# A change to a kernel

A Trainium2 kernel in Tile for eight cores. Each change is traced through the code before it is run; then its result is given, and at the end why.

## The inputs

From the reference program:

~~~python
kernel_name = 'mk_xattn_seq_d1_seqx_r2_51e4e8'
~~~

The reference program's inputs, by name, type and shape, before any split over the cores:

~~~text
x: bfloat16 [4, 2048, 640]
ctx_768: bfloat16 [4, 154, 384]
L0_xattn_Wq: bfloat16 [640, 640]
L0_xattn_Wk: bfloat16 [384, 640]
L0_xattn_Wv: bfloat16 [384, 640]
L0_xattn_Wq_ca: bfloat16 [4, 640]
L0_xattn_Wk_ca: bfloat16 [384, 640]
L0_xattn_Wv_ca: bfloat16 [384, 640]
L0_xattn_Wout: bfloat16 [640, 640]
L0_xattn_b_out: bfloat16 [640]
~~~

## The kernel

This version passes the check below.

~~~python
import ml_dtypes
import numpy as np
from concourse import mybir, bass
from concourse.libnrt import PhysicalAddress, get_dma_mask_from_physical, logical_to_physical_core_id
BATCH = ("core_a", "core_b")
F32 = mybir.dt.float32
BF = mybir.dt.bfloat16
ALU = mybir.AluOpType
AX = mybir.AxisListType
ACTF = mybir.ActivationFunctionType
H, NH, D, SK, CAD, S = 640, 8, 80, 150, 384, 2048
SC = float(1.0 / np.sqrt(80.0))
CQ = 193
PAIRS = [(j, h) for j in range(5) for h in range(NH) if max(128 * j, D * h) < min(128 * j + 128, D * h + D)]
JH = [[h for (jj, h) in PAIRS if jj == j] for j in range(5)]
JOFF = [PAIRS.index((j, JH[j][0])) for j in range(5)]
def input_shard_spec():
    return {"x": (BATCH, None, None), "ctx_768": (BATCH, None, None)}
def _consts():
    p = np.arange(128)
    m = np.zeros((128, 5, 8), np.float32)
    for j in range(5):
        for h in range(8):
            v = 128 * j + p - D * h
            m[:, j, h] = (v >= 0) & (v < D)
    mask2 = np.stack([((p // 4) % 8) == h for h in range(8)], 1).astype(np.float32)
    sel = np.zeros((128, 128), np.float32)
    for t in range(4):
        sel[t] = (p % 4) == t
    cb = np.concatenate([np.eye(128, dtype=np.float32), sel, m.reshape(128, 40), mask2], 1).astype(ml_dtypes.bfloat16)
    idx = np.linspace(0, CAD - 1, S).astype(np.int64)
    e = np.zeros((2, 98, 1024), np.float32)
    for half in range(2):
        for t in range(1024):
            w = t // 512
            c = idx[1024 * half + t] - 191 * half - 95 * w
            e[half, c, t] = 1.0
    return cb, e.astype(ml_dtypes.bfloat16)
def kernel(tc, ins, outs):
    nc = tc.nc
    out = outs[0]
    x, ctx = ins["x"], ins["ctx_768"]
    W = {k: ins["L0_xattn_" + k][:] if k == "b_out" else ins["L0_xattn_" + k][:, :] for k in ("Wq", "Wk", "Wv", "Wq_ca", "Wk_ca", "Wv_ca", "Wout", "b_out")}
    cb, e = _consts()
    grp = np.repeat(np.eye(32, dtype=np.float32), 4, axis=0)
    id_d = nc.inline_tensor(np.concatenate([np.eye(128, dtype=np.float32), grp], 1), name="const_i")
    cb_d = nc.inline_tensor(cb, name="const_b")
    e_d = nc.inline_tensor(e, name="const_e")
    pid = nc.sync.partition_id()
    half = nc.sync.snap(pid % 2)
    big = tc.sbuf_pool(name="big", bufs=1)
    work = tc.sbuf_pool(name="work", bufs=2)
    psA = tc.psum_pool(name="psA", bufs=2)
    psB = tc.psum_pool(name="psB", bufs=3)
    psU = tc.psum_pool(name="psU", bufs=1)
    with big as bp, work as wp, psA as pa, psB as pb, psU as pu:
        T = lambda shape, dt, name: bp.tile(shape, dt, name=name)
        NT = 8
        y = [T([128, H], BF, f"y{i}") for i in range(NT)]
        EN = mybir.EngineType
        early = tc.sbuf_pool(name="early", bufs=1)
        ep = early.__enter__()
        T2 = lambda shape, dt, name: ep.tile(shape, dt, name=name)
        ctx1 = T2([128, CAD], BF, "ctx1")
        ctx2 = T2([26, CAD], BF, "ctx2")
        can = T2([4, CAD], BF, "can")
        wqca = T2([4, H], BF, "wqca")
        cbt = T([128, cb.shape[1]], BF, "cbt")
        et = T([98, 1024], BF, "et")
        xT = T2([128, 5, 1024], BF, "xT")
        wq = T2([128, 5, H], BF, "wq")
        wqT = T2([128, 5, H], BF, "wqT")
        wk = T2([128, 3, 320], BF, "wk")
        wv = T2([128, 3, 320], BF, "wv")
        wkca = T2([128, 3, H], BF, "wkca")
        wvca = T2([128, 3, 320], BF, "wvca")
        wo = T([128, 5, H], BF, "wo")
        xb = T([128, NT, H], BF, "xb")
        bb = T([128, H], BF, "bb")
        wz = T2([128, 512], BF, "wz")
        mine, far = half * 320, 320 - half * 320
        def wload(t, w):
            nc.sync.dma_start(out=t[:], in_=w.rearrange("(k p) f -> p k f", p=128))
        def wcols(t, w, c0, n0=0):
            nc.sync.dma_start(out=t[:, :, n0:n0 + 320], in_=w[:, bass.ds(c0, 320)].rearrange("(k p) f -> p k f", p=128))
        tok0 = [half * 1024, half * 1024 + 512]
        def xtload(g):
            nc.sync.dma_start_transpose(out=xT[:, :, 512 * g:512 * g + 512], in_=x[0, bass.ds(tok0[g], 512), :])
        manual = tc.manual_schedule(engines={EN.PE, EN.Activation, EN.DVE, EN.Pool, EN.SP})
        manual.__enter__()
        idf_t = T([128, 160], F32, "idf")
        idf = idf_t[:, 0:128]
        nc.scalar.dma_start(out=cbt[:], in_=cb_d[:, :])
        nc.scalar.dma_start(out=wqca[:], in_=W["Wq_ca"])
        nc.scalar.dma_start(out=can[:], in_=ctx[0, 150:154, :])
        xtload(0)
        nc.scalar.dma_start(out=ctx1[:], in_=ctx[0, 0:128, :])
        nc.scalar.dma_start(out=ctx2[:], in_=ctx[0, 128:154, :])
        wcols(wq, W["Wq"], mine)
        wcols(wq, W["Wq"], far, 320)
        halfv = nc.vector.snap(nc.vector.partition_id() % 2)
        xtload(1)
        nc.sync.dma_start_transpose(out=wqT[:], in_=W["Wq"])
        wload(wkca, W["Wk_ca"])
        wcols(wk, W["Wk"], mine)
        wcols(wvca, W["Wv_ca"], mine)
        wcols(wv, W["Wv"], mine)
        nc.sync.dma_start(out=et[:], in_=e_d[bass.ds(half, 1), :, :].squeeze(0))
        nc.sync.dma_start(out=idf_t[:], in_=id_d[:, :])
        mask1 = cbt[:, 256:296].rearrange("p (j h) -> p j h", h=8)
        mask2 = cbt[:, 296:304]
        idb = cbt[:, 0:128]
        sel = cbt[0:4, 128:256]
        bank = lambda dt=F32, nm="pb": pb.tile([128, 512 if dt == F32 else 1024], dt, name="pb")
        nc.vector.memset(wz[:], 0.0)
        dummy = wp.tile([128, 1], F32, name="dummy")
        nc.scalar.activation(dummy[:], wz[:, 0:1], ACTF.Exp)
        encT = T2([128, 3, 288], BF, "encT")
        caT = T2([128, 3, 160], BF, "caT")
        xbt = T2([128, 16, 8, 32], BF, "xbt")
        vz = T([128, 10, 160], BF, "vz")
        pp = [T([128, 8, 160], BF, f"pp{i}") for i in range(2)]
        nc.gpsimd.memset(encT[:, :, 144:160], 0.0)
        nc.gpsimd.memset(caT[:], 0.0)
        nc.gpsimd.memset(xbt[:, 0:8], 0.0)
        nc.gpsimd.memset(xbt[:, 0:8, :, 24:25], 1.0)
        nc.gpsimd.memset(vz[:, 0:5], 0.0)
        for t in pp:
            nc.gpsimd.memset(t[:, :, 150:160], 0.0)
        ps = bank()
        for i in range(5):
            nc.tensor.matmul(ps[:], wz[:, 0:128], wz[:], start=True, stop=True)
        ps = bank(BF)
        for j in range(5):
            nc.tensor.transpose(ps[:, 4 * j:4 * j + 4], wqca[:, 128 * j:128 * j + 128], idb[0:4, 0:4])
        wbd = T2([128, 5, 8, 4], BF, "wbd")
        nc.vector.tensor_tensor(
            wbd[:], ps[:, 0:20].rearrange("p (j t) -> p j t", t=4).unsqueeze(2).to_broadcast([128, 5, 8, 4]),
            mask1.unsqueeze(3).to_broadcast([128, 5, 8, 4]), ALU.mult)
        ps = bank()
        nc.tensor.matmul(ps[:, 0:CAD], sel, can[:], start=True, stop=True)
        psca = ps
        cabd = T2([128, 8, CQ], BF, "cabd")
        def cabuild(h0, h1):
            nc.vector.tensor_tensor(
                cabd[:, h0:h1], psca[:, bass.ds(halfv * 191, CQ)].unsqueeze(1).to_broadcast([128, h1 - h0, CQ]),
                mask2[:, h0:h1].unsqueeze(2).to_broadcast([128, h1 - h0, CQ]), ALU.mult)
        cabd2 = cabd[:].rearrange("p h c -> p (h c)")
        mu = T([128, 1], F32, "mu")
        fence = T([128, 2], BF, "fence")
        kp = T([128, 4, 128], BF, "kp")
        kraw = T2([128, 2, 128], F32, "kraw")
        kfar = T2([128, 2, 128], F32, "kfar")
        qT = T([128, 5, 1024], BF, "qT")
        pca = {}
        def enctr():
            ps = bank(BF)
            ps3 = ps[:, 0:480].rearrange("p (k c) -> p k c", c=160)
            for k in range(3):
                nc.tensor.transpose(ps3[:, k, 0:128], ctx1[:, 128 * k:128 * k + 128], idb)
                nc.tensor.transpose(ps3[:, k, 128:154], ctx2[:, 128 * k:128 * k + 128], idb[0:26, 0:26])
            nc.vector.tensor_copy(encT[:, :, 0:150], ps3[:, :, 0:150])
            nc.vector.tensor_copy(caT[:, :, 150:154], ps3[:, :, 150:154])
            nc.vector.tensor_copy(encT[:, :, 160:288], encT[:, :, 0:128])
        def kprime(g):
            ps = bank()
            for k in range(5):
                for q in range(4):
                    nc.tensor.matmul(ps[32 * q:32 * q + 32, 0:128], wbd[:, k].rearrange("p h t -> p (h t)"),
                                     xT[:, k, 512 * g + 128 * q:512 * g + 128 * q + 128],
                                     start=(k == 0), stop=(k == 4), skip_group_check=True)
            if g == 0:
                for k in range(5):
                    for q in range(4):
                        nc.tensor.matmul(ps[32 * q:32 * q + 32, 128:129], wbd[:, k].rearrange("p h t -> p (h t)"),
                                         xT[:, k, 0:1], start=False, stop=(k == 4), skip_group_check=True)
                nc.vector.tensor_scalar(kp[:, g, :], ps[:, 0:128], ps[:, 128:129], SC, op0=ALU.subtract, op1=ALU.mult)
                nc.vector.tensor_copy(mu[:], ps[:, 128:129])
            else:
                nc.vector.tensor_scalar(kp[:, g, :], ps[:, 0:128], mu[:], SC, op0=ALU.subtract, op1=ALU.mult)
            nc.vector.tensor_copy(kraw[:, g, :], ps[:, 0:128])
        def kprime_far():
            nc.vector.tensor_scalar(kp[:, 2:4, :], kfar[:], mu[:], SC, op0=ALU.subtract, op1=ALU.mult)
        def quad(g, hp):
            if hp == 0:
                pca[g] = ep.tile([128, 4, 8 * CQ], BF, name="pca", bufs=3)
            t = pca[g]
            ss = [pa.tile([128, 2, 512], F32, name="s") for _ in range(2)]
            for q in range(4):
                nc.tensor.matmul(ss[q // 2][:, q % 2, 0:2 * CQ], kp[32 * q:32 * q + 32, g, :],
                                 cabd2[32 * q:32 * q + 32, 2 * CQ * hp:2 * CQ * hp + 2 * CQ], start=True, stop=True)
            for a in range(2):
                nc.scalar.activation(t[:, 2 * a:2 * a + 2, 2 * CQ * hp:2 * CQ * hp + 2 * CQ], ss[a][:, :, 0:2 * CQ], ACTF.Exp)
        held = {}
        def qproj(g, m, eng=None, k0=0, k1=5):
            if k0 == 0:
                held[g, m] = bank()
            ps = held[g, m]
            for k in range(k0, k1):
                nc.tensor.matmul(ps[:], wq[:, k, 128 * m:128 * m + 128], xT[:, k, 512 * g:512 * g + 512],
                                 start=(k == 0), stop=(k == 4))
            if k1 < 5:
                return
            if eng is None:
                nc.vector.tensor_copy(qT[:, m, 512 * g:512 * g + 512], ps[:])
            else:
                nc.scalar.copy(qT[:, m, 512 * g:512 * g + 512], ps[:])
        u = pu.tile([128, 512], F32, name="u")
        def xbproj(g):
            for a in range(2):
                ps = bank()
                p4 = ps[:].rearrange("p (t h x) -> p t h x", t=2, h=8)
                for t in range(2):
                    kt = 4 * g + 2 * a + t
                    for j in range(5):
                        n = len(JH[j])
                        nc.tensor.matmul(p4[:, t, JH[j][0]:JH[j][0] + n, 0:24], xT[:, j, 128 * kt:128 * kt + 128],
                                         bbk[:, JOFF[j]:JOFF[j] + n, :],
                                         start=(t == 0 and j == 0), stop=(j == 4), skip_group_check=True)
                nc.vector.tensor_copy(xbt[:, 4 * g + 2 * a:4 * g + 2 * a + 2, :, 0:24], p4[:, :, :, 0:24])
        def capv(g):
            for q in range(4):
                kt = 4 * g + q
                for h in range(8):
                    r = 32 * (h % 4)
                    nc.tensor.matmul(u[r:r + 32, CQ * (h // 4):CQ * (h // 4) + CQ], xbt[:, kt, h, :],
                                     pca[g][:, q, CQ * h:CQ * h + CQ],
                                     start=(kt == 0 and h < 4), stop=(kt == 15), skip_group_check=True)
        qd = tc.dram_tile([H, 512], BF, name="qd")
        qh = T([80, 8, 1024], BF, "qh")
        kh = T([80, 8, SK], BF, "kh")
        kT = T2([128, 3, SK], BF, "kT")
        def qmap():
            nc.sync.dma_start(out=qd[:, :].rearrange("(j p) t -> p j t", p=128), in_=qT[:, :, 0:512])
            nc.sync.dma_start(out=qh[:, :, 0:512], in_=qd[:, :].rearrange("(h d) t -> d h t", d=80))
        def remap(dst, src, j, heads):
            for h in heads:
                lo, hi = max(128 * j, D * h), min(128 * j + 128, D * h + D)
                nc.sync.dma_start(out=dst(h)[lo - D * h:hi - D * h], in_=src(j)[lo - 128 * j:hi - 128 * j])
        def qmap1(j):
            remap(lambda h: qh[:, h, 512:1024], lambda j: qT[:, j, 512:1024], j, JH[j])
        def kproj():
            ps = bank()
            for j in range(3):
                m = 128 if j < 2 else 64
                for k in range(3):
                    nc.tensor.matmul(ps[0:m, SK * j:SK * j + SK], wk[:, k, 128 * j:128 * j + m], encT[:, k, 0:SK],
                                     start=(j == 0 and k == 0), stop=(k == 2), skip_group_check=True)
            nc.vector.tensor_scalar_mul(kT[:, 0:2, :].rearrange("p j c -> p (j c)"), ps[:, 0:2 * SK], SC)
            nc.vector.tensor_scalar_mul(kT[0:64, 2, :], ps[0:64, 2 * SK:3 * SK], SC)
            for j in range(3):
                remap(lambda h: kh[:, h, :], lambda j: kT[:, j, :], j, [h for h in JH[j] if h < 4])
        k2 = T([128, 5, 4], F32, "k2")
        k2d = T([128, 5, 3], F32, "k2d")
        k2b = T([128, 5, 8, 3], BF, "k2b")
        bbk = T([128, 12, 24], BF, "bbk")
        def k2proj():
            ps = bank()
            pk = ps[:, 0:20].rearrange("p (j t) -> p j t", t=4)
            for j in range(5):
                for k in range(3):
                    nc.tensor.matmul(pk[:, j, :], wkca[:, k, 128 * j:128 * j + 128], caT[:, k, 150:154],
                                     start=(j == 0 and k == 0), stop=(k == 2), skip_group_check=True)
            nc.vector.tensor_scalar_mul(k2[:], pk, SC)
            nc.vector.tensor_tensor(k2d[:], k2[:, :, 0:3], k2[:, :, 3:4].to_broadcast([128, 5, 3]), ALU.subtract)
            nc.vector.tensor_tensor(k2b[:], k2d[:].unsqueeze(2).to_broadcast([128, 5, 8, 3]),
                                    mask1.unsqueeze(3).to_broadcast([128, 5, 8, 3]), ALU.mult)
        def bproj():
            ps = bank()
            pbm = ps[:, 0:120].rearrange("p (j x) -> p j x", x=24)
            for jo in range(5):
                for j in range(5):
                    nc.tensor.matmul(pbm[:, jo, :], wqT[:, j, 128 * jo:128 * jo + 128], k2b[:, j].rearrange("p h t -> p (h t)"),
                                     start=(jo == 0 and j == 0), stop=(j == 4), skip_group_check=True)
            for j in range(5):
                n = len(JH[j])
                nc.vector.tensor_tensor(
                    bbk[:, JOFF[j]:JOFF[j] + n, :], pbm[:, j, :].unsqueeze(1).to_broadcast([128, n, 24]),
                    mask1[:, j, JH[j][0]:JH[j][0] + n].unsqueeze(2).to_broadcast([128, n, 24]), ALU.mult)
        VC = [sorted({(128 * c) // 160, (128 * c + 127) // 160}) for c in range(10)]
        def vproj(cs, eng):
            ps = bank()
            off, cps = 0, []
            for c in cs:
                n = 80 * len(VC[c])
                st = (128 * c) % 160
                h0 = VC[c][0]
                for k in range(3):
                    nc.tensor.matmul(ps[:, off:off + n], encT[:, k, st:st + 128], wv[:, k, 80 * h0:80 * h0 + n],
                                     start=(c == cs[0] and k == 0), stop=(k == 2), skip_group_check=True)
                split = 160 - st if st else 128
                for i, h in enumerate(VC[c]):
                    lo, hi = (0, min(split, 128)) if i == 0 else (split, 128)
                    r = lo
                    while r < hi:
                        step = min(hi - r, {0: 128, 32: 32, 64: 64, 96: 32}[r])
                        cps.append((r, step, c, 80 * i, off + 80 * i))
                        r += step
                off += n
            for r, step, c, o, po in cps:
                if eng == "act":
                    nc.scalar.copy(vz[r:r + step, c, o:o + 80], ps[r:r + step, po:po + 80])
                else:
                    nc.vector.tensor_copy(vz[r:r + step, c, o:o + 80], ps[r:r + step, po:po + 80])
        v2 = T([128, 4, 80], BF, "v2")
        def v2proj():
            ps = bank()
            for k in range(3):
                nc.tensor.matmul(ps[:, 0:320], caT[:, k, 26:154], wvca[:, k, :], start=(k == 0), stop=(k == 2))
            nc.vector.tensor_copy(v2[96:128].rearrange("p h d -> p (h d)"), ps[96:128, 0:320])
        def v2place():
            for h in range(4):
                c, r = divmod(160 * h + 150, 128)
                nc.sync.dma_start(out=vz[r:r + 4, c, 0:80], in_=v2[124:128, h, :])
        def warm(n):
            ps = bank()
            for i in range(n):
                nc.tensor.matmul(ps[:], wz[:, 0:128], wz[:], start=True, stop=True)
        p2e = T([128, NT, 8, 4], F32, "p2e")
        s4 = T([98, 2, 8, 4], F32, "s4")
        nc.vector.memset(s4[:], 0.0)
        def expand(w):
            ps = bank()
            for i in range(4):
                nc.tensor.matmul(ps[:, 32 * i:32 * i + 32], et[:, 512 * w + 128 * i:512 * w + 128 * i + 128], p2[:, w, :],
                                 start=(i == 0), stop=True, skip_group_check=True)
            p3 = ps[:, 0:128].rearrange("p (i x) -> p i x", x=32)
            for a in range(2):
                o = halfv * 16 if a == 0 else 16 - halfv * 16
                nc.vector.tensor_copy(p2e[:, 4 * w:4 * w + 4, 4 * a:4 * a + 4, :].rearrange("p i h t -> p i (h t)"), p3[:, :, bass.ds(o, 16)])
        st = {}
        def score(i, a, now=True):
            tk = slice(128 * i, 128 * i + 128)
            if a == 0:
                st[i] = dict(nm=wp.tile([128, 8], F32, name="nm"), l=wp.tile([128, 8], F32, name="l"), rl=wp.tile([128, 8], F32, name="rl"),
                             PT=wp.tile([128, 10, 128], BF, name="PT"), O=wp.tile([128, 8, 80], BF, name="O"), OT=wp.tile([128, 5, 128], BF, name="OT"))
            nm, l = st[i]["nm"], st[i]["l"]
            s = pa.tile([128, 2, 512], F32, name="s")
            for k in range(4):
                nc.tensor.matmul(s[:, k // 2, SK * (k % 2):SK * (k % 2) + SK], qh[:, 4 * a + k, tk], kh[:, 4 * a + k, :],
                                 start=(k % 2 == 0), stop=(k % 2 == 1), skip_group_check=True)
            st[i][a] = s
            if now:
                rowmax(i, a)
        def rowmax(i, a):
            nc.vector.tensor_reduce(st[i]["nm"][:, 4 * a:4 * a + 4], st[i][a][:, :, 0:300].rearrange("p b (h k) -> p b h k", k=SK),
                                    AX.X, ALU.max, negate=True)
        def expo(i, a):
            P, nm, l, s = pp[i % 2], st[i]["nm"], st[i]["l"], st[i][a]
            for k in range(4):
                h = 4 * a + k
                nc.scalar.activation(P[:, h, 0:SK], s[:, k // 2, SK * (k % 2):SK * (k % 2) + SK], ACTF.Exp,
                                     bias=nm[:, h:h + 1], accum_out=l[:, h:h + 1])
        def pca_(i, a):
            P, l = pp[i % 2], st[i]["l"]
            hs = slice(4 * a, 4 * a + 4)
            nc.gpsimd.tensor_tensor(P[:, hs, 150:154], p2e[:, i, hs, :], l[:, hs].unsqueeze(2).to_broadcast([128, 4, 4]), ALU.mult)
        def xbadd(i):
            nc.gpsimd.tensor_tensor(xb[:, i, :], xb[:, i, :], bb[:], ALU.add)
        def ptr(i, a):
            PT = st[i]["PT"]
            Pf = pp[i % 2][:].rearrange("p h k -> p (h k)")
            ps = bank(BF)
            for c in range(5):
                cc_ = 5 * a + c
                nc.tensor.transpose(ps[:, 128 * c:128 * c + 128], Pf[:, 128 * cc_:128 * cc_ + 128], idb)
            if a:
                nc.vector.reciprocal(st[i]["rl"][:], st[i]["l"][:])
                nc.vector.tensor_copy(PT[:, 5:10, :].rearrange("p c t -> p (c t)"), ps[:, 0:640])
            else:
                nc.scalar.copy(PT[:, 0:5, :].rearrange("p c t -> p (c t)"), ps[:, 0:640])
        def pv(i, a):
            PT, O, rl, l = st[i]["PT"], st[i]["O"], st[i]["rl"], st[i]["l"]
            ps = bank()
            for c in range(5 * a, 5 * a + 5):
                n = 80 * len(VC[c])
                o = 80 * (VC[c][0] - 4 * a)
                nc.tensor.matmul(ps[:, o:o + n], PT[:, c, :], vz[:, c, 0:n], start=(c == 5 * a), stop=(c == 5 * a + 4), skip_group_check=True)
            nc.vector.tensor_tensor(O[:, 4 * a:4 * a + 4, :], ps[:, 0:320].rearrange("p (h d) -> p h d", d=80),
                                    rl[:, 4 * a:4 * a + 4].unsqueeze(2).to_broadcast([128, 4, 80]), ALU.mult)
        def otr(i):
            O, OT = st[i]["O"], st[i]["OT"]
            Of = O[:].rearrange("p h d -> p (h d)")
            ps, p2_ = bank(BF), pu.tile([128, 1024], BF, name="u")
            for j in range(5):
                o = p2_[:, 128 * (j - 3):128 * (j - 3) + 128] if j >= 3 else ps[:, 128 * j:128 * j + 128]
                nc.tensor.transpose(o, Of[:, 128 * j:128 * j + 128], idb)
            nc.vector.tensor_copy(OT[:, 0:3, :].rearrange("p c t -> p (c t)"), ps[:, 0:384])
            nc.scalar.copy(OT[:, 3:5, :].rearrange("p c t -> p (c t)"), p2_[:, 0:256])
        def wout(i, a):
            OT = st[i]["OT"]
            ps = pu.tile([128, 512], F32, name="u") if a else bank()
            for j in range(5):
                nc.tensor.matmul(ps[:, 0:320], OT[:, j, :], wo[:, j, 320 * a:320 * a + 320], start=(j == 0), stop=(j == 4))
            nc.vector.tensor_tensor(y[i][:, 320 * a:320 * a + 320], ps[:, 0:320], xb[:, i, 320 * a:320 * a + 320], ALU.add)
        LIMIT = 60.0
        camax = T2([128, 1], F32, "camax")
        kmax = T2([128, 1], F32, "kmax")
        okf = T2([1, 2], F32, "okf")
        oki = T2([1, 1], mybir.dt.int32, "oki")
        def guard():
            nc.vector.tensor_reduce(kmax[:], kp[:].rearrange("p g k -> p (g k)"), AX.X, ALU.max, apply_absolute_value=True)
            nc.vector.tensor_tensor(kmax[:], kmax[:], camax[:], ALU.mult)
        def guard2():
            ps = bank()
            nc.tensor.matmul(ps[0:1, 0:32], kmax[:], idf_t[:, 128:160], start=True, stop=True)
            nc.vector.tensor_reduce(okf[:, 0:1], ps[0:1, 0:32], AX.X, ALU.max)
            nc.vector.tensor_scalar(oki[:], okf[:, 0:1], LIMIT, None, op0=ALU.is_le)
        mx4 = T2([98, 4], F32, "mx4")
        mx1 = T2([98, 1], F32, "mx1")
        nmB = T2([98, 2, 128], BF, "nmB")
        pex = T2([128, CQ], BF, "pex")
        cah = T2([128, CQ], BF, "cah")
        kpg = T2([128, 128], BF, "kpg")
        xbh = T2([128, 4, 32], BF, "xbh")
        def exact(tp):
            tph = tp[0:98, :].rearrange("p (w h x) -> p w h x", w=2, h=8)
            with tc.For_i(0, 8) as h:
                nc.vector.tensor_copy(cah[:], cabd[:, bass.ds(h, 1), :].squeeze(1))
                for w in range(2):
                    for q in range(4):
                        ps = bank()
                        nc.tensor.matmul(ps[0:98, :], cah[32 * q:32 * q + 32, 95 * w:95 * w + 98],
                                         kp[32 * q:32 * q + 32].rearrange("p g k -> p (g k)"), start=True, stop=True)
                        nc.vector.tensor_reduce(mx4[:, q:q + 1], ps[0:98, :], AX.X, ALU.max)
                    nc.vector.tensor_reduce(mx1[:], mx4[:], AX.X, ALU.max, negate=True)
                    nc.vector.tensor_copy(nmB[:, w, :], mx1[:].to_broadcast([98, 128]))
                acc = bank()
                nc.tensor.matmul(acc[0:98, 0:64], wz[:, 0:98], wz[:, 0:64], start=True, stop=False, skip_group_check=True)
                with tc.For_i(0, 4) as g:
                    nc.vector.tensor_copy(kpg[:], kp[:, bass.ds(g, 1), :].squeeze(1))
                    nc.vector.tensor_copy(xbh[:], xbt[:, bass.ds(g * 4, 4), bass.ds(h, 1), :].squeeze(2))
                    for q in range(4):
                        ps = bank()
                        nc.tensor.matmul(ps[:, 0:CQ], kpg[32 * q:32 * q + 32, :], cah[32 * q:32 * q + 32, :],
                                         start=True, stop=False, skip_group_check=True)
                        nc.tensor.matmul(ps[:, 0:98], nmB[:, 0, :], idb[0:98, 0:98], start=False, stop=False, skip_group_check=True)
                        nc.tensor.matmul(ps[:, 98:CQ], nmB[:, 1, :], idb[0:98, 3:98], start=False, stop=True, skip_group_check=True)
                        nc.scalar.activation(pex[:], ps[:, 0:CQ], ACTF.Exp)
                        for w in range(2):
                            nc.tensor.matmul(acc[0:98, 32 * w:32 * w + 32], pex[:, 95 * w:95 * w + 98], xbh[:, q, :],
                                             start=False, stop=False, skip_group_check=True)
                nc.vector.tensor_copy(tph[:, :, bass.ds(h, 1), :].squeeze(2), acc[0:98, 0:64].rearrange("p (w x) -> p w x", w=2))
        cabuild(0, 2)
        warm(2)
        kprime(0)
        warm(1)
        quad(0, 0)
        cabuild(2, 4)
        cabuild(4, 6)
        cabuild(6, 8)
        nc.vector.tensor_reduce(camax[:], psca[:, 0:CAD], AX.X, ALU.max, apply_absolute_value=True)
        enctr()
        qproj(0, 0, None, 0, 3)
        quad(0, 1)
        qproj(0, 0, None, 3, 5)
        qproj(0, 1, None, 0, 3)
        quad(0, 2)
        qproj(0, 1, None, 3, 5)
        qproj(0, 2, None, 0, 3)
        quad(0, 3)
        kprime(1)
        nc.gpsimd.tensor_copy(fence[:, 0:1], xT[:, 4, 1023:1024])
        nc.gpsimd.tensor_copy(fence[:, 1:2], wqT[:, 4, 639:640])
        with tc.collective(replica_groups=[list(range(8))], shared_outs=[kfar[:], xbt[:, 8:16], kh[:, 4:8, :], vz[:, 5:10, :]],
                           sems=4, stream="swap") as cx:
            def swap(dst, src, sem):
                for arm in tc.SwitchCoreId([EN.Pool], n=512):
                    rank = arm.logical % 8
                    tgt = logical_to_physical_core_id(arm.logical - rank + (rank ^ 1), arm.node_id_4, trn_type="TRN2")
                    pa_ = PhysicalAddress.from_phys(tgt)
                    cx.remote_dma(dst, src, remote_sem=sem, pid=pa_.pnc, routing_id=pa_.rid,
                                  dma_engine_mask=get_dma_mask_from_physical(arm.pa.phys, tgt))
            swap(kfar[:], kraw[:], cx.sems[0])
            cx.wait_inc(cx.sems[0], 16, acquire=[kfar[:]])
            qproj(0, 2, None, 3, 5)
            quad(1, 0)
            qproj(0, 3)
            quad(1, 1)
            qproj(0, 4)
            qmap()
            quad(1, 2)
            k2proj()
            kproj()
            quad(1, 3)
            kprime_far()
            bproj()
            vproj((3, 4), "dve")
            quad(2, 0)
            xbproj(0)
            v2proj()
            quad(2, 1)
            xbproj(1)
            swap(kh[:, 4:8, :], kh[:, 0:4, :], cx.sems[2])
            swap(xbt[:, 8:16], xbt[:, 0:8], cx.sems[1])
            vproj((0, 1, 2), "dve")
            v2place()
            quad(2, 2)
            guard()
            capv(0)
            quad(2, 3)
            swap(vz[:, 5:10, :], vz[:, 0:5, :], cx.sems[3])
            cx.wait_inc(cx.sems[1], 16, acquire=[xbt[:, 8:16]])
            cx.wait_inc(cx.sems[2], 16, acquire=[kh[:, 4:8, :]])
            cx.wait_inc(cx.sems[3], 16, acquire=[vz[:, 5:10, :]])
            qproj(1, 0)
            qmap1(0)
            nc.sync.dma_start(out=xb[:], in_=x[0, bass.ds(half * 1024, 1024), :].rearrange("(t p) f -> p t f", p=128))
            nc.sync.dma_start(out=bb[:], in_=W["b_out"].partition_broadcast(128))
            nc.sync.dma_start(out=wo[:, 0:2, :], in_=W["Wout"][bass.ds(mine, 256), :].rearrange("(k p) f -> p k f", p=128))
            nc.sync.dma_start(out=wo[0:64, 2, :], in_=W["Wout"][bass.ds(mine + 256, 64), :])
            nc.sync.dma_start(out=wo[64:128, 2, :], in_=W["Wout"][bass.ds(far, 64), :])
            nc.sync.dma_start(out=wo[:, 3:5, :], in_=W["Wout"][bass.ds(far + 64, 256), :].rearrange("(k p) f -> p k f", p=128))
            quad(3, 0)
            guard2()
            capv(1)
            quad(3, 1)
            qproj(1, 1)
            qmap1(1)
            ok = nc.values_load(oki[:], engines=[EN.PE, EN.Activation, EN.DVE, EN.Pool, EN.SP], skip_runtime_bounds_check_because="0/1 flag, only compared")
            quad(3, 2)
            qproj(1, 2)
            qmap1(2)
            xbadd(0)
            xbadd(1)
            quad(3, 3)
            capv(2)
        score(0, 0)
        capv(3)
        us = T2([128, 2, 2, 98], F32, "us")
        rl2 = T([98, 2, 8], F32, "rl2")
        prod = T2([98, 2, 8, 24], F32, "prod")
        m2 = T([98, 2, 8], F32, "m2")
        e4 = T([98, 2, 8, 4], F32, "e4")
        l2 = T([98, 2, 8], F32, "l2")
        p2 = T([98, 2, 32], BF, "p2")
        tp = pu.tile([128, 512], F32, name="u")
        tv = tp[0:98, :].rearrange("p (w h x) -> p w h x", w=2, h=8)
        def soft1(w):
            nc.vector.reciprocal(rl2[:, w], tv[:, w, :, 24])
            nc.vector.tensor_tensor(prod[:, w], tv[:, w, :, 0:24], rl2[:, w].unsqueeze(2).to_broadcast([98, 8, 24]), ALU.mult)
            nc.vector.tensor_reduce(s4[:, w, :, 0:3], prod[:, w].rearrange("p h (y t) -> p y t h", t=3), AX.X, ALU.add)
            nc.vector.tensor_reduce(m2[:, w], s4[:, w], AX.X, ALU.max)
            nc.vector.tensor_tensor(e4[:, w], s4[:, w], m2[:, w].unsqueeze(2).to_broadcast([98, 8, 4]), ALU.subtract)
        def soft2(w):
            nc.scalar.activation(e4[:, w], e4[:, w], ACTF.Exp)
        def soft3(w):
            nc.vector.tensor_reduce(l2[:, w], e4[:, w], AX.X, ALU.add)
            nc.vector.reciprocal(l2[:, w], l2[:, w])
            nc.vector.tensor_tensor(p2[:, w].rearrange("p (h t) -> p h t", t=4), e4[:, w], l2[:, w].unsqueeze(2).to_broadcast([98, 8, 4]), ALU.mult)
        uw = u[:, 0:2 * CQ].rearrange("p (a c) -> p a c", a=2)
        for w in range(2):
            nc.scalar.copy(us[:, w], uw[:, :, 95 * w:95 * w + 98])
        expo(0, 0)
        score(0, 1)
        for w in range(2):
            for a in range(2):
                nc.tensor.transpose(tp[0:98, 256 * w + 128 * a:256 * w + 128 * a + 128], us[:, w, a, :], idf)
        with tc.If(ok >= 1, preferred_fallthrough_block=False) as safe:
            pass
        with safe.Else():
            exact(tp)
        soft1(0)
        qproj(1, 3, "act")
        qmap1(3)
        soft2(0)
        expo(0, 1)
        soft3(0)
        score(1, 0, False)
        qproj(1, 4, None, 0, 3)
        expand(0)
        qproj(1, 4, None, 3, 5)
        qmap1(4)
        pca_(0, 0)
        pca_(0, 1)
        rowmax(1, 0)
        ptr(0, 0)
        ptr(0, 1)
        expo(1, 0)
        pca_(1, 0)
        score(1, 1)
        soft1(1)
        soft2(1)
        expo(1, 1)
        pca_(1, 1)
        pv(0, 0)
        pv(0, 1)
        soft3(1)
        expand(1)
        early.__exit__(None, None, None)
        late = tc.sbuf_pool(name="late", bufs=1)
        lp = late.__enter__()
        evA = [lp.tile([128, 3, H], BF, name=f"evA{i}") for i in range(NT)]
        evB = [lp.tile([128, 4, H], BF, name=f"evB{i}") for i in range(NT)]
        ov = out.rearrange("b (h t p) f -> p t (b h) f", h=2, p=128)
        with tc.collective(replica_groups=[list(range(8))], shared_outs=[t[:] for t in evA + evB], sems=2 * NT) as cc:
            def send(i, c0, c1, sA, sB):
                for arm in tc.SwitchCoreId([EN.Pool], n=512):
                    rank = arm.logical % 8
                    tgt = logical_to_physical_core_id(arm.logical - rank, arm.node_id_4, trn_type="TRN2")
                    pa_ = PhysicalAddress.from_phys(tgt)
                    if rank == 0:
                        if i == 0:
                            cc.wait_entry_barrier(synchronizes=[t[:] for t in evA + evB])
                        cc.wait_inc(sA, 3 * 16, acquire=[evA[i][:, :, c0:c1]])
                        cc.wait_inc(sB, 4 * 8, acquire=[evB[i][:, :, c0:c1]])
                    else:
                        dst = evA[i][:, rank - 1, c0:c1] if rank < 4 else evB[i][:, rank - 4, c0:c1]
                        cc.remote_dma(dst, y[i][:, c0:c1], remote_sem=sA if rank < 4 else sB, pid=pa_.pnc, routing_id=pa_.rid,
                                      dma_engine_mask=get_dma_mask_from_physical(arm.pa.phys, tgt))
                nc.sync.dma_start(out=ov[:, i, 0, c0:c1], in_=y[i][:, c0:c1], cond=(pid == 0))
                nc.sync.dma_start(out=ov[:, i, 1:4, c0:c1], in_=evA[i][:, :, c0:c1], cond=(pid == 0))
                nc.sync.dma_start(out=ov[:, i, 4:8, c0:c1], in_=evB[i][:, :, c0:c1], cond=(pid == 0))
            for i in range(1, NT + 1):
                n = i + 1 < NT
                if n:
                    score(i + 1, 0)
                if i < NT:
                    ptr(i, 0)
                otr(i - 1)
                if i < NT:
                    ptr(i, 1)
                if n:
                    expo(i + 1, 0)
                    pca_(i + 1, 0)
                    score(i + 1, 1)
                    expo(i + 1, 1)
                    pca_(i + 1, 1)
                    xbadd(i + 1)
                if i < NT:
                    pv(i, 0)
                wout(i - 1, 0)
                if i < NT:
                    pv(i, 1)
                wout(i - 1, 1)
                send(i - 1, 0, 640, cc.sems[2 * i - 2], cc.sems[2 * i - 1])
        manual.__exit__(None, None, None)
        late.__exit__(None, None, None)
~~~

## The check

Each version is built for the chip and then run in the instruction-level simulator with its race detector on. The run must end, and the outputs must be finite and agree with the reference within bounds. A version can fail by a data race, a semaphore race, a deadlock, NaN or inf, wrong values, a read of memory that it has not written, or a refusal by the build. The simulator fills memory that was never written with NaN and refuses most reads of bytes that still belong to an earlier tile. Tile gives a tile its slot at its first write; tiles of one tag take their slots in the order in which the code first writes them, while other ready work may be reordered; a deadlock over slots is found when the kernel is built.

## Change 1, to the kernel above

~~~diff
--- before.py
+++ after.py
@@ -199,8 +199,10 @@
             for k in range(k0, k1):
                 nc.tensor.matmul(ps[:], wq[:, k, 128 * m:128 * m + 128], xT[:, k, 512 * g:512 * g + 512],
                                  start=(k == 0), stop=(k == 4))
-            if k1 < 5:
-                return
+            if k1 == 5 and eng != "later":
+                qevac(g, m, eng)
+        def qevac(g, m, eng=None):
+            ps = held[g, m]
             if eng is None:
                 nc.vector.tensor_copy(qT[:, m, 512 * g:512 * g + 512], ps[:])
             else:
@@ -345,9 +347,9 @@
         def rowmax(i, a):
             nc.vector.tensor_reduce(st[i]["nm"][:, 4 * a:4 * a + 4], st[i][a][:, :, 0:300].rearrange("p b (h k) -> p b h k", k=SK),
                                     AX.X, ALU.max, negate=True)
-        def expo(i, a):
+        def expo(i, a, k0=0, k1=4):
             P, nm, l, s = pp[i % 2], st[i]["nm"], st[i]["l"], st[i][a]
-            for k in range(4):
+            for k in range(k0, k1):
                 h = 4 * a + k
                 nc.scalar.activation(P[:, h, 0:SK], s[:, k // 2, SK * (k % 2):SK * (k % 2) + SK], ACTF.Exp,
                                      bias=nm[:, h:h + 1], accum_out=l[:, h:h + 1])
@@ -536,18 +538,27 @@
         p2 = T([98, 2, 32], BF, "p2")
         tp = pu.tile([128, 512], F32, name="u")
         tv = tp[0:98, :].rearrange("p (w h x) -> p w h x", w=2, h=8)
-        def soft1(w):
-            nc.vector.reciprocal(rl2[:, w], tv[:, w, :, 24])
-            nc.vector.tensor_tensor(prod[:, w], tv[:, w, :, 0:24], rl2[:, w].unsqueeze(2).to_broadcast([98, 8, 24]), ALU.mult)
-            nc.vector.tensor_reduce(s4[:, w, :, 0:3], prod[:, w].rearrange("p h (y t) -> p y t h", t=3), AX.X, ALU.add)
-            nc.vector.tensor_reduce(m2[:, w], s4[:, w], AX.X, ALU.max)
-            nc.vector.tensor_tensor(e4[:, w], s4[:, w], m2[:, w].unsqueeze(2).to_broadcast([98, 8, 4]), ALU.subtract)
-        def soft2(w):
-            nc.scalar.activation(e4[:, w], e4[:, w], ACTF.Exp)
-        def soft3(w):
-            nc.vector.tensor_reduce(l2[:, w], e4[:, w], AX.X, ALU.add)
-            nc.vector.reciprocal(l2[:, w], l2[:, w])
-            nc.vector.tensor_tensor(p2[:, w].rearrange("p (h t) -> p h t", t=4), e4[:, w], l2[:, w].unsqueeze(2).to_broadcast([98, 8, 4]), ALU.mult)
+        def soft1():
+            for w in range(2):
+                nc.vector.reciprocal(rl2[:, w], tv[:, w, :, 24])
+            for w in range(2):
+                nc.vector.tensor_tensor(prod[:, w], tv[:, w, :, 0:24], rl2[:, w].unsqueeze(2).to_broadcast([98, 8, 24]), ALU.mult)
+            for w in range(2):
+                nc.vector.tensor_reduce(s4[:, w, :, 0:3], prod[:, w].rearrange("p h (y t) -> p y t h", t=3), AX.X, ALU.add)
+            for w in range(2):
+                nc.vector.tensor_reduce(m2[:, w], s4[:, w], AX.X, ALU.max)
+            for w in range(2):
+                nc.vector.tensor_tensor(e4[:, w], s4[:, w], m2[:, w].unsqueeze(2).to_broadcast([98, 8, 4]), ALU.subtract)
+        def soft2():
+            for w in range(2):
+                nc.scalar.activation(e4[:, w], e4[:, w], ACTF.Exp)
+        def soft3():
+            for w in range(2):
+                nc.vector.tensor_reduce(l2[:, w], e4[:, w], AX.X, ALU.add)
+            for w in range(2):
+                nc.vector.reciprocal(l2[:, w], l2[:, w])
+            for w in range(2):
+                nc.vector.tensor_tensor(p2[:, w].rearrange("p (h t) -> p h t", t=4), e4[:, w], l2[:, w].unsqueeze(2).to_broadcast([98, 8, 4]), ALU.mult)
         uw = u[:, 0:2 * CQ].rearrange("p (a c) -> p a c", a=2)
         for w in range(2):
             nc.scalar.copy(us[:, w], uw[:, :, 95 * w:95 * w + 98])
@@ -560,17 +571,16 @@
             pass
         with safe.Else():
             exact(tp)
-        soft1(0)
-        qproj(1, 3, "act")
+        soft1()
+        qproj(1, 3, "later")
+        score(1, 0, False)
+        expo(0, 1, 0, 2)
+        soft2()
+        expo(0, 1, 2, 4)
+        soft3()
+        expand(0)
+        qevac(1, 3, "act")
         qmap1(3)
-        soft2(0)
-        expo(0, 1)
-        soft3(0)
-        score(1, 0, False)
-        qproj(1, 4, None, 0, 3)
-        expand(0)
-        qproj(1, 4, None, 3, 5)
-        qmap1(4)
         pca_(0, 0)
         pca_(0, 1)
         rowmax(1, 0)
@@ -579,14 +589,14 @@
         expo(1, 0)
         pca_(1, 0)
         score(1, 1)
-        soft1(1)
-        soft2(1)
+        expand(1)
+        qproj(1, 4, None, 0, 3)
         expo(1, 1)
         pca_(1, 1)
         pv(0, 0)
         pv(0, 1)
-        soft3(1)
-        expand(1)
+        qproj(1, 4, None, 3, 5)
+        qmap1(4)
         early.__exit__(None, None, None)
         late = tc.sbuf_pool(name="late", bufs=1)
         lp = late.__enter__()
~~~

### Trace

1. The diff, hunk by hunk.
 - `qproj`: the evacuation becomes `qevac(g, m, eng)`, run when `k1 == 5 and eng != "later"`. It touches `held`, tag `pb` and `qT`.
 - `expo`: gains `k0, k1` (default 0, 4). It touches `pp`, `l` and tag `s`.
 - `soft1/2/3`: lose the `w` argument and loop over both windows, operation by operation. They touch `tp`, `rl2`, `prod`, `s4`, `m2`, `e4`, `l2`, `p2`.
 - Call site 1: `soft1()`, `qproj(1, 3, "later")`, `score(1, 0, False)`, half of `expo(0, 1)`, `soft2()`, the other half, `soft3()`, `expand(0)`, `qevac(1, 3, "act")`, `qmap1(3)`. `qproj(1, 4)` leaves this place.
 - Call site 2: `expand(1)` follows `score(1, 1)`; `qproj(1, 4)` is split around `expo(1, 1)`, `pca_(1, 1)` and the two `pv`. `qmap1(4)` comes last before `early.__exit__`.

2. Does every `qproj` still evacuate exactly once? `qproj(0, 0, None, 0, 3)` has k1 = 3, so it does nothing more; `(…, 3, 5)` has k1 = 5 and eng None, so `qevac` copies on Vector. `qproj(0, 3)` and `(1, 0)` use the defaults and copy at once. `(1, 3, "later")` skips, and `qevac(1, 3, "act")` takes `held[1, 3]` and runs `nc.scalar.copy`. `(1, 4)` evacuates on its second call. `qevac` is defined in the same body before any call. All ten pieces of `qT` are written, each once.

3. Does a held bank starve tag `pb` (3 slots)? First writes in order after the `If`: qproj13, expand0, ptr00, ptr01, expand1, qproj14, pv00, pv01, then the loop's ptr(1,0).
 - If slots were taken strictly in turn: qproj13 in 0, expand0 in 1, ptr00 in 2, ptr01 in 0.
 - Slots passing strictly in turn, ptr01 would need qproj13 released, by the ACT copy `qevac(1, 3, "act")`. That copy waits only for the five matmuls of qproj13, which precede ptr01 on TensorE.
 - In that order expand1 in 1 waits for expand0's Vector copies; qproj14 in 2 waits for ptr00's ACT copy, `nc.scalar.copy(PT[:, 0:5, :]…)`.
 - In the same order pv00 in 0 waits for ptr01's Vector copy; pv01 in 1 waits for expand1's copies. ptr(1,0) in 2 would wait for qevac(1,4) on Vector, whose matmuls are already earlier on TensorE.
 - While qproj14 is half done, two slots serve pv00 and pv01, and the next request comes after its second half. No release stands behind the request that needs it.

4. Could the two slots of tag `s` close a cycle? score(0,0) and score(0,1) fill them. score(1,0), now earlier, needs `expo(0, 0)` finished; that is on ACT ahead of the transposes, and its inputs are score(0,0) and its rowmax. score(1,1) needs both halves of `expo(0, 1)`, which sit on ACT before `qevac`. The second half follows soft2, which waits for soft1 on Vector, which waits for the `tp` transposes, all before score(1,0). The chain runs forward only.

5. Engine orders, to be sure.
 - ACT: us copies, expo(0,0), expo(0,1) heads 4-5, soft2 twice, heads 6-7, qevac13, ptr00 copy, expo(1,0), expo(1,1).
 - Vector: soft1, soft3, expand0 copies, rowmax(1,0), ptr01 reciprocal and copy, rowmax(1,1), expand1 copies, pv00, pv01, qevac14.
 - TensorE: qproj13, score(1,0), expand0, ptr00, ptr01, score(1,1), expand1, qproj14 k 0-2, pv00, pv01, qproj14 k 3-4.
 - soft3 waits for soft2; expand0 waits for soft3; pca_(0,·) on Pool waits for expand0 and for `expo(0, 1)`; ptr00 waits for Pool. `rowmax(1, 0)` needs only score(1,0). Every wait points to something earlier in code order, so no loop exists.

6. Are values preserved in the softmax regrouping? Each operation indexes `[:, w]`, so window 0 and 1 are disjoint. `s4[..., 3]` stays 0 from `nc.vector.memset(s4[:], 0.0)`. Writers precede readers in code: rl2, prod, s4, m2, e4, then Exp, l2, p2. The Trainium skill warns that Vector's drain does not make a same-engine read-after-write safe; here the dependencies between tiles are semaphores generated for those accesses, so an order is given for each w. All arithmetic is unchanged.

7. Is `p2e` ready for each reader? expand(0) writes `p2e[:, 0:4]`; expand(1) writes `p2e[:, 4:8]`. pca_(0,·) and pca_(1,·) read index 0 and 1, after expand(0). Index 4 is first read in the loop at i = 3, after expand(1). Both p2 windows exist after the single `soft3()`.

8. Does a head of `expo` get lost? Calls (0,2) and (2,4) give k = 0,1 and 2,3, h = 4,5 and 6,7: columns `l[:, 4:8]` all written. `nm[:, 4:8]` comes from `rowmax(0, 1)` inside score(0,1), before the `If`. ptr01's `reciprocal` of all eight follows.

9. Is `qh` complete when scores need it? score(1,·) reads tokens 128..255 and score(2..3) up to 511, all from `qmap`. score(4,0), at i = 3 of the loop, is the first to read 512..1023; `qmap1(3)` and `qmap1(4)` are earlier in code, so score(4,1), which reads the heads they write, waits for their DMAs. The partial-head reads of JH[3] and JH[4] are written from `qT[:, 3]` and `qT[:, 4]` after their copies.

10. Does late qproj14 read freed memory? `xT` and `wq` belong to `early`; the last matmuls stand just before `early.__exit__`. evA and evB take those bytes afterwards, and the collective's entry depends on the released tiles. Pool reaching that entry waits for TensorE's k 3-4 matmuls, which need no later Pool work. `us`, `prod` and `xbt` were read earlier still.

11. PSUM conflicts: `tp` (tag `u`, one slot) is read by Vector in soft1 only, while ACT reads an `s` tile and TensorE writes `pb` and `s` banks. The Trainium skill says collisions are per bank and quadrant; these are other banks. qproj14's pause lets pv matmuls go between, in other banks, so their `start` clears none of qproj14's written bits. The `If` branch opens with no new bank held, since qproj13 is written after it. `otr(0)` reuses tag `u` only after soft1.

12. Weighing: neither a slot cycle nor a stale read was found. The riskiest new access is the qproj14 accumulation left open across pv00 and pv01 with 3 slots; it closes because pv00 and pv01 wait on ptr01's and expand1's Vector copies, both ahead of qevac14. The forecast is a pass.

Verdict before the run: it passes the check (chance of passing: 89 in 100).

### Result

The version passed the check.

## Why change 1 passed

A near version deadlocked:

~~~text
concourse.bass_interp.DeadlockException: Deadlock detected!
Tile pb_2938 (needed by I-2924, BassTileConditionalBlock from kernel.py::572) is waiting for a slot of tag 'pb' (without tag= or offset=, a tile's tag is its name) of pool 'psB' (bufs=3); only 1 of that tag's slots is held (by pb_2907), but this control-flow block can't start until as many are free as its body uses.
If the tiles on a line above must be live at the same time, raise bufs= for their tag or give some of them another tag.
Core 0, ins I-3011, InstReciprocal from kernel.py::543 deadlocked waiting for instruction I-3010, InstTensorCopy from kernel.py::445 to complete in instruction I-3011
[cut]
~~~

From that version to this one:

~~~diff
--- before.py
+++ after.py
@@ -568,6 +568,4 @@
             for a in range(2):
                 nc.tensor.transpose(tp[0:98, 256 * w + 128 * a:256 * w + 128 * a + 128], us[:, w, a, :], idf)
-        qproj(1, 3, "later")
-        score(1, 0, False)
         with tc.If(ok >= 1, preferred_fallthrough_block=False) as safe:
             pass
@@ -575,4 +573,6 @@
             exact(tp)
         soft1()
+        qproj(1, 3, "later")
+        score(1, 0, False)
         expo(0, 1, 0, 2)
         soft2()
~~~

The easiest place to break is the bank that `qproj(1, 3, "later")` takes. It leaves the call unreleased until `qevac(1, 3, "act")`, several lines later. The rule comes from the near version's message: the conditional block "can't start until as many are free as its body uses". `exact(tp)` draws from the same tag, through `ps = bank()` and `acc = bank()`, out of three slots in `psB`.

The near version wrote the held bank before `with tc.If(ok >= 1, ...)`. Only one slot was held, by pb_2907, which must be qproj13's bank, the only one taken before the block whose last use stands after it; yet two free slots were not enough, so the block needed all three. The release stood after the block in the code, behind `soft1()`, `soft2()` and `soft3()`. So the block waited for the release and the release waited behind the block. The reported reciprocal, I-3011, likely from `soft1`, was stuck on the block's copy into `tph`, likely I-3010.

In this version `qproj(1, 3, "later")` comes after `soft1()`, hence after the block. Banks taken before the block all have their last use earlier in the code; `qproj(1, 2)`, for example, evacuates at once. Moving `score(1, 0, False)` concerns tag `s`, which the body does not use.

After the block, the open `qproj(1, 4)` bank leaves two slots, and `pv(0, 0)` and `pv(0, 1)` get those slots from banks whose copies are written ahead of them.

On a chip. No chip run of this version is shown, and a pass in the simulator leaves that open.

The trace in hindsight. Step 11 decided it, in one sentence: "The `If` branch opens with no new bank held, since qproj13 is written after it." It did not add that the block needs three slots free at once; the near run shows that. Step 12 put the main risk elsewhere, on `qproj(1, 4)`.

One step is false. Step 3: "That copy waits only for the five matmuls of qproj13." On ScalarE it also stands behind both halves of `expo(0, 1)` and both `soft2` activations, as step 5 lists; the `soft2` activations in turn wait for Vector's `soft1` work. The slot order still closes.

The result settles, for the simulator, the doubts over tags `pb` and `s` and over the reuse of `early`'s bytes.

To carry over. When a change splits a PSUM write from its evacuation, check whether a conditional block whose body writes new tiles of the same tag stands between them; the block starts only when as many slots are free as those tiles use, even if most already are.
